# A change to a kernel

A Trainium2 kernel in raw Bass. Each change is traced through the code before it is run; then its result is given, and at the end why.

## The inputs

From the reference program:

~~~python
kernel_name = 'mk_adj_preln_d4_adj_r2_e67ba2'
~~~

The reference program's inputs, by name, type and shape:

~~~text
x: float32 [4096, 128]
adj: float32 [4096, 4096]
L0_gnn_W1: float32 [128, 256]
L0_gnn_b1: float32 [256]
L0_gnn_W2: float32 [256, 128]
L0_gnn_b2: float32 [128]
L1_gnn_beta: float32 [1]
L2_gnn_W: float32 [2, 128, 64]
L2_gnn_a_self: float32 [2, 64]
L2_gnn_a_neigh: float32 [2, 64]
L2_gnn_bias: float32 [128]
L3_gnn_W: float32 [4, 128, 128]
L3_gnn_a_src: float32 [4, 128]
L3_gnn_a_tgt: float32 [4, 128]
~~~

## The kernel

This version passes the check below. Parts that the changes do not touch are left out, as marked.

~~~python
from contextlib import ExitStack
import numpy as np
import concourse.bass as bass
import concourse.mybir as mybir
F32 = mybir.dt.float32
F16 = mybir.dt.float16
I32 = mybir.dt.int32
ALU = mybir.AluOpType
ACT = mybir.ActivationFunctionType
X_AXIS = mybir.AxisListType.X
P = 128
N = 4096
D = 128
HID = 256
NT = N // P
BANK = 512
TPB = BANK // P
NCH = N // BANK
NQ = 4
QT = NT // NQ
H2, DH2 = 2, 64
H3 = 4
# ... lines 23 to 35 left out
def ts(i, n):
    return slice(i * n, (i + 1) * n)
# ... lines 38 to 46 left out
def row_tiles(dram):
    return dram.rearrange("(t p) d -> p t d", p=P)
# ... lines 49 to 86 left out
def transpose_rows_pe(nc, pe, rows, banks, identity, done, taken, ready=None):
    for c in range(NCH):
        if c >= len(banks):
            pe.wait_ge(taken, c - len(banks) + 1)
        if ready is not None and c % (NCH // NQ) == 0:
            pe.wait_ge(ready, c // (NCH // NQ) + 1)
        for s in range(TPB):
            last = nc.tensor.transpose(banks[c % len(banks)][:, ts(s, P)], rows(c * TPB + s), identity)
        last.then_inc(done, 1)
# ... lines 96 to 105 left out
        def _(pool):
            pool.sem_clear(range(first, end))
X_IN = "".join(f"x_in{q} " for q in range(NQ))
def sems(nc, mem, phase, names):
    return {n: mem.enter_context(nc.semaphore(f"{phase}_{n}")) for n in names.split()}
def layer0_features(nc, g, x_dram):
    with ExitStack() as mem:
        x = mem.enter_context(nc.sbuf_tensor("l0_x", [P, NT, D], F32))
        sq = mem.enter_context(nc.sbuf_tensor("l0_sq", [P, NT, D], F32))
        mean, var, inv = (mem.enter_context(nc.sbuf_tensor(f"l0_{n}", [P, NT], F32)) for n in ("mean", "var", "inv"))
        s = sems(nc, mem, "l0", X_IN + "ident zeroed centered squared var std rows tangent norm2 norm chain")
        h = g.rows
        block = mem.enter_context(nc.Block())
        @block.sync
        def _(sp):
            load_rows(nc, sp, x, x_dram, s)
        @block.gpsimd
        def _(pool):
            nc.gpsimd.memset(g.ones[:, :], 1.0).then_inc(s["ident"], 1)
            nc.gpsimd.memset(g.identity[:, :], 0.0).then_inc(s["zeroed"], 1)
            pool.wait_ge(s["zeroed"], 1)
            nc.gpsimd.affine_select(out=g.identity[:, :], in_=g.identity[:, :], compare_op=ALU.not_equal,
                                    fill=1.0, base=0, pattern=[[-1, P]], channel_multiplier=1).then_inc(s["ident"], 1)
# ... lines 129 to 145 left out
        def _(act):
            layer_norm_act(nc, act, s, h, sq, var)
            squares_act(nc, act, s, "tangent", h, sq)
            act.wait_ge(s["norm2"], 1)
            nc.scalar.activation(var[:, :], var[:, :], ACT.Sqrt).then_inc(s["norm"], 1)
def layer0_aggregate(nc, g, adj, adj_t):
    GR = BANK // P
    NG = NT // GR
# ... lines 154 to 158 left out
    BANKS = 4
    with ExitStack() as mem:
        blk = [mem.enter_context(nc.sbuf_tensor(f"a_adj{c}", [P, GR, CHT * P], F32)) for c in range(NLOAD)]
        out = [mem.enter_context(nc.sbuf_tensor(f"a_out{c}", [P, STT, BANK], F32)) for c in range(SLOTS)]
        tp = [mem.enter_context(nc.psum_tensor(f"a_tp{b}", [P, BANK], F32)) for b in range(BANKS)]
        acc = mem.enter_context(nc.psum_tensor("a_acc", [P, BANK], F32))
# ... lines 165 to 167 left out
        block = mem.enter_context(nc.Block())
# ... lines 169 to 175 left out
        def _(sp):
            def load(grp, c):
                src = adj_v[grp] if isinstance(grp, int) else adj_v[bass.ds(grp, 1)].rearrange("o p s j -> (o p) s j")
                sp.dma_start(blk[c][:, :, :], src[:, :, ts(c, CHT * P)]).then_inc(loaded[c], 16)
            def stores(grp, c):
                for q in (2 * c, 2 * c + 1):
                    sp.wait_ge(s["multiplied"], grp * NT + (q + 1) * STT)
                    sp.dma_start(adj_t_v[q, :, :, columns(grp)], out[q % SLOTS][:, :, :]).then_inc(stored[q % SLOTS], 16)
            for c in range(NLOAD):
                load(0, c)
            with sp.Fori(0, NG - 1) as grp:
                for c in range(NLOAD):
                    stores(grp, c)
                    load(grp + 1, c)
            for c in range(NLOAD):
                stores(NG - 1, c)
            for c in range(SLOTS):
                sp.wait_ge(stored[c], 16 * NG * NST // SLOTS)
        @block.tensor
        def _(pe):
            def copied(grp, jt, ahead):
                return grp * (NT // 2) + (jt - ahead) // 2 + 1
            def group(grp, first):
                for jt in range(NT + 1):
                    if jt < NT:
# ... lines 201 to 204 left out
                        for r in range(GR):
                            last = nc.tensor.transpose(tp[jt % BANKS][:, ts(r, P)],
# ... lines 207 to 234 left out
        def _(act):
            copies(act, nc.scalar.copy, 0, s["copied_act"])
        @block.vector
        def _(dve):
            copies(dve, nc.vector.tensor_copy, 1, s["copied_dve"])
def layer0_combine(nc, g, w1, b1, w2, b2, x_dram, x1_dram):
    HM = HID // P
    with ExitStack() as mem:
        agg = mem.enter_context(nc.sbuf_tensor("c_agg", [P, NT, D], F32))
        sq = mem.enter_context(nc.sbuf_tensor("c_sq", [P, NT, D], F32))
        x = mem.enter_context(nc.sbuf_tensor("c_x", [P, NT, D], F32))
        w1_sb = mem.enter_context(nc.sbuf_tensor("c_w1", [P, HID], F32))
        w2_sb = mem.enter_context(nc.sbuf_tensor("c_w2", [P, HM, D], F32))
        b1_sb = mem.enter_context(nc.sbuf_tensor("c_b1", [P, HM], F32))
        b2_sb = mem.enter_context(nc.sbuf_tensor("c_b2", [P, 1, D], F32))
        hid = [[mem.enter_context(nc.sbuf_tensor(f"c_hid{b}{m}", [P, BANK], F32)) for m in range(HM)] for b in range(2)]
        mean, n, inv, e, cosh = (mem.enter_context(nc.sbuf_tensor(f"c_{k}", [P, NT], F32)) for k in ("mean", "n", "inv", "e", "cosh"))
        banks = [mem.enter_context(nc.psum_tensor(f"c_bank{b}", [P, BANK], F32)) for b in range(2 * HM)]
        mlp = [mem.enter_context(nc.psum_tensor(f"c_mlp{b}", [P, BANK], F32)) for b in range(2)]
# ... lines 254 to 257 left out
        block = mem.enter_context(nc.Block())
        @block.sync
        def _(sp):
            sp.dma_start(x[:, :, :], row_tiles(x_dram)).then_inc(s["x_in"], 16)
            sp.dma_start(w1_sb[:, :], w1).then_inc(s["weights"], 16)
            sp.dma_start(w2_sb[:, :, :], w2.rearrange("(m p) d -> p m d", p=P)).then_inc(s["weights"], 16)
            with nc.allow_non_contiguous_dma("two columns of biases"):
                sp.dma_start(b1_sb[:, :], b1.rearrange("(m p) -> p m", p=P)).then_inc(s["weights"], 16)
            sp.dma_start(b2_sb[:, 0, :], b2.partition_broadcast(P)).then_inc(s["weights"], 16)
            for q in range(NQ):
                sp.wait_ge(s["added"], (q + 1) * CPQ)
                sp.dma_start(row_tiles(x1_dram)[:, ts(q, QT), :], x[:, ts(q, QT), :]).then_inc(s["x_out"], 16)
            sp.wait_ge(s["x_out"], 16 * NQ)
        @block.tensor
        def _(pe):
# ... lines 273 to 283 left out
            def output(c):
# ... lines 285 to 287 left out
                for r in range(TPB):
                    for m in range(HM):
                        last = nc.tensor.matmul(mlp[c % 2][:, ts(r, D)], hid[c % 2][m][:, ts(r, P)], w2_sb[:, m, :],
# ... lines 291 to 329 left out
        def _(dve):
            link = Link(dve, s["chain"])
            for q in range(NQ):
                last = sum_squares_dve(nc, dve, s, q, 0, sq, n)
# ... lines 334 to 344 left out
            for q in range(NQ):
                last = sum_squares_dve(nc, dve, s, q, NQ, sq, n)
# ... lines 347 to 371 left out
            for c in range(NCH):
                dve.wait_ge(s["mlp"], c + 1)
                part = x[:, ts(c, TPB), :].rearrange("p t d -> p (t d)")
                nc.vector.tensor_tensor(part, mlp[c % 2][:, :], part, ALU.add).then_inc(s["added"], 1)
# ... lines 376 to 383 left out
def layer1_features(nc, g, beta, left_dram):
    with ExitStack() as mem:
        sq = mem.enter_context(nc.sbuf_tensor("f1_sq", [P, NT, D], F32))
        left = mem.enter_context(nc.sbuf_tensor("f1_left", [P, NT, 2, P], F16))
        n, log, inv = (mem.enter_context(nc.sbuf_tensor(f"f1_{k}", [P, NT], F32)) for k in ("n", "log", "inv"))
        half_beta, share, inv_step = (mem.enter_context(nc.sbuf_tensor(f"f1_{k}", [P, 1], F32))
                                      for k in ("half_beta", "share", "inv_step"))
        tp = [mem.enter_context(nc.psum_tensor(f"f1_tp{b}", [P, BANK], F32)) for b in range(4)]
        lp = [mem.enter_context(nc.psum_tensor(f"f1_lp{b}", [P, BANK], F32)) for b in range(4)]
# ... lines 393 to 395 left out
        block = mem.enter_context(nc.Block())
        @block.sync
        def _(sp):
            sp.dma_start(half_beta[:, :], beta.partition_broadcast(P)).then_inc(s["beta_in"], 16)
            for q in range(NQ):
                sp.wait_ge(s["low"], (q + 1) * (NCH // NQ))
                sp.dma_start(left_dram[:, ts(q, QT), :, :], left[:, ts(q, QT), :, :]).then_inc(s["left_out"], 16)
            sp.wait_ge(s["left_out"], 16 * NQ)
        @block.vector
        def _(dve):
            link = Link(dve, s["chain"])
            scale_dve(nc, dve, link, s, h, var)
            for q in range(NQ):
                last = sum_squares_dve(nc, dve, s, q, 0, sq, n)
# ... lines 410 to 435 left out
        def _(act):
            root_act(nc, act, s, var)
            squares_act(nc, act, s, "rows", h, sq)
            act.wait_ge(s["norm2"], 1)
            nc.scalar.activation(n[:, :], n[:, :], ACT.Sqrt).then_inc(s["norm"], 1)
            act.wait_ge(s["clamped"], 1)
            nc.scalar.activation(log[:, :], n[:, :], ACT.Ln).then_inc(s["log"], 1)
            for c in range(NCH):
                act.wait_ge(s["transposed"], c + 1)
                nc.scalar.copy(g.unit_hi[:, ts(c, BANK)], tp[c % 4][:, :]).then_inc(s["high"], 1)
                nc.scalar.activation(left[:, ts(c, TPB), 0, :], tp[c % 4][:, :].rearrange("p (t c) -> p t c", t=TPB),
                                     ACT.Identity, scale=share[:, :]).then_inc(s["high"], 1)
            transpose_rows_act(nc, act, lambda c: g.log_row[:, ts(c, BANK)], lp, s["spread"], s["spread_out"])
        @block.tensor
        def _(pe):
            transpose_rows_pe(nc, pe, lambda t: sq[:, t, :], tp, g.identity[:, :], s["transposed"], s["low"], s["unit"])
            pe.wait_ge(s["log"], 1)
            for c in range(NCH):
                if c >= len(lp):
                    pe.wait_ge(s["spread_out"], c - len(lp) + 1)
                for r in range(TPB):
                    t = c * TPB + r
                    last = nc.tensor.matmul(lp[c % len(lp)][:, ts(r, P)], log[:, t:t + 1].to_broadcast([P, P]),
                                            g.identity[:, :], start=True, stop=True)
                last.then_inc(s["spread"], 1)
def layer2_features(nc, g, x_dram, w, a_self, a_neigh):
    with ExitStack() as mem:
        x = mem.enter_context(nc.sbuf_tensor("f2_x", [P, NT, D], F32))
        sq = mem.enter_context(nc.sbuf_tensor("f2_sq", [P, NT, D], F32))
        h = mem.enter_context(nc.sbuf_tensor("f2_h", [P, NT, D], F32))
        h_t = mem.enter_context(nc.sbuf_tensor("f2_ht", [P, N], F32))
        mean, var = (mem.enter_context(nc.sbuf_tensor(f"f2_{k}", [P, NT], F32)) for k in ("mean", "var"))
        w_sb = mem.enter_context(nc.sbuf_tensor("f2_w", [P, D + H2], F32))
# ... lines 469 to 472 left out
        tp = [mem.enter_context(nc.psum_tensor(f"f2_tp{b}", [P, BANK], F32)) for b in range(4)]
# ... lines 474 to 476 left out
        block = mem.enter_context(nc.Block())
# ... lines 478 to 482 left out
        def _(sp):
            load_rows(nc, sp, x, x_dram, s)
            sp.dma_start(w_sb[:, 0:D].rearrange("p (h d) -> p h d", h=H2), w.rearrange("h f d -> f h d")).then_inc(s["w_in"], 16)
            sp.dma_start(a_sb[:, 0, :], a_self.rearrange("h d -> (h d)").partition_broadcast(P)).then_inc(s["w_in"], 16)
            sp.dma_start(a_sb[:, 1, :], a_neigh.rearrange("h d -> (h d)").partition_broadcast(P)).then_inc(s["w_in"], 16)
        @block.vector
        def _(dve):
            link = Link(dve, s["chain"])
            layer_norm_dve(nc, dve, link, s, x, h, sq, mean, var)
            dve.wait_ge(s["w_in"], 48)
            for k, dst in ((0, w_sb[:, D:D + H2]), (1, w_neigh[:, :])):
                link(nc.vector.tensor_tensor(wa[:, k, :], w_sb[:, 0:D], a_sb[:, k, :], ALU.mult))
                link(nc.vector.tensor_reduce(dst, wa[:, k, :].rearrange("p (h d) -> p h d", h=H2), X_AXIS, ALU.add))
            for k in range(H2):
                nc.vector.tensor_scalar(w_neigh_all[:, k, :], g.ones[:, :], w_neigh[:, k:k + 1], None,
                                        ALU.mult).then_inc(s["weights"], 1)
            dve.wait_ge(s["projected"], NCH)
            nc.vector.tensor_copy(g.self_col[:, :, :], ps_self[:, :, :])
            spread_out(dve, nc.vector.tensor_copy, 1, s["spread_dve"])
        @block.scalar
        def _(act):
            layer_norm_act(nc, act, s, h, sq, var)
            transpose_rows_act(nc, act, lambda c: h_t[:, ts(c, BANK)], tp, s["transposed"], s["copied"])
            transpose_rows_act(nc, act, lambda c: g.rows[:, ts(c, TPB), :].rearrange("p t d -> p (t d)"), tp,
                               s["projected"], s["projected_out"])
            spread_out(act, nc.scalar.copy, 0, s["spread_act"])
        @block.tensor
        def _(pe):
            transpose_rows_pe(nc, pe, lambda t: h[:, t, :], tp, g.identity[:, :], s["transposed"], s["copied"], s["rows"])
            pe.wait_ge(s["weights"], H2)
            for c in range(NCH):
# ... lines 514 to 516 left out
                for r in range(TPB):
                    t = c * TPB + r
                    nc.tensor.matmul(ps_self[:, t, :], h_t[:, ts(t, P)], w_sb[:, D:D + H2], start=True, stop=True)
                    last = nc.tensor.matmul(tp[c % 4][:, ts(r, P)], h_t[:, ts(t, P)], w_sb[:, 0:D], start=True, stop=True)
# ... lines 521 to 528 left out
def masked_attention(nc, g, layer, adj, x_dram, x_next_dram, bias=None, left_dram=None):
    heads = 1 if layer == 1 else H2
    UN = 4
    RT = UN // heads
# ... lines 533 to 535 left out
    TPN = 2 if layer == 1 else 4
    TB = NT // TPB
    EX = 1 if layer == 1 else 2
# ... lines 539 to 541 left out
    with ExitStack() as mem:
# ... lines 543 to 547 left out
        part = sb("part", [P, N])
# ... lines 549 to 553 left out
        inv = sb("inv", [P, 2, UN])
        spare = sb("spare", [P, 1])
        tp = [psum(f"tp{b}", [P, TPB, P]) for b in range(TPN)]
# ... lines 557 to 563 left out
        else:
            sums = sb("sums", [P, UN])
            val, low, bias_sb = sb("val", [P, RT, D]), sb("low", [P, RT, D]), sb("bias", [P, D])
# ... lines 567 to 569 left out
        block = mem.enter_context(nc.Block())
# ... lines 571 to 589 left out
        def _(sp):
            def load(k, slot):
                src = adj_v[k] if isinstance(k, int) else adj_v[bass.ds(k, 1)].rearrange("o p j -> (o p) j")
                sp.dma_start(adj_sb[slot][:, :], src).then_inc(adj_in[slot], 16)
            if layer == 2:
                sp.dma_start(bias_sb[:, :], bias.partition_broadcast(P)).then_inc(s["bias_in"], 16)
            def load_left(k, b):
                src = left_dram[:, k, :, :] if isinstance(k, int) else \
# ... lines 598 to 612 left out
        def _(pool):
            def load(r):
                pool.dma_start(xg[:, :, :], row_tile(x_dram, RT * r, RT)).then_inc(s["x_in"], 16)
            def store(r):
                pool.wait_ge(s["x_ready"], r + 1)
                pool.dma_start(row_tile(x_next_dram, RT * r, RT), xg[:, :, :]).then_inc(s["x_out"], 16)
                pool.wait_ge(s["x_out"], (r + 1) * 16)
            load(0)
            with pool.Fori(0, NR - 1) as r:
                store(r)
                load(r + 1)
            store(NR - 1)
        @block.tensor
        def _(pe):
            def products(k, r, u, c):
# ... lines 628 to 634 left out
                for part, (lhs, rhs) in enumerate(((hi, g.unit_hi), (hi, g.unit_lo), (lo, g.unit_hi))):
                    for q in range(2):
                        last = nc.tensor.matmul(ps_s[c % 2][:, ts(q, BANK)], lhs, rhs[:, ts(2 * c + q, BANK)],
                                                start=(part == 0), stop=(part == 2))
                last.then_inc(s["products"], 1)
            def transposes(k, u, b):
# ... lines 641 to 646 left out
                for r in range(TPB):
                    last = nc.tensor.transpose(tp[b % TPN][:, r, :], score[u % 2][:, ts(b * TPB + r, P)], g.identity[:, :])
                last.then_inc(s["transposed"], 1)
            def values(k, r, u, first, n):
# ... lines 651 to 660 left out
                for jt in range(half * NT // 2 + first, half * NT // 2 + first + n):
                    cols = slice(0, D) if layer == 1 else ts(pair, DH2)
# ... lines 663 to 666 left out
            def rows_back(r):
# ... lines 668 to 671 left out
                for t in range(RT):
                    last = nc.tensor.transpose(ps_rows[:, ts(t, P)], out_t[:, ts(t, P)], g.identity[:, :])
                last.then_inc(s["rows"], 1)
            def slot(k, r, u):
# ... lines 676 to 700 left out
        def _(act):
            def gate(k):
                if not live(k, NU):
                    return
                row = slice(k, k + 1) if isinstance(k, int) else bass.ds(k, 1)
# ... lines 706 to 709 left out
            def softmax(k, u, r):
# ... lines 711 to 715 left out
                for x in range(EX):
                    cols = score[u % 2][:, ts(x, N // EX)]
# ... lines 718 to 737 left out
            def elu_exp(r):
                if live(r, NR):
                    act.wait_ge(s["lowered"], r + 1)
                    nc.scalar.activation(low[:, :, :], low[:, :, :], ACT.Exp).then_inc(s["elu_exp"], 1)
            def slot(k, r, u):
# ... lines 743 to 754 left out
        def _(dve):
# ... lines 756 to 758 left out
            def invert(r):
                if live(r, NR):
                    dve.wait_ge(s["exped"], (r + 1) * UN * EX)
                    if EX == 2:
                        nc.vector.tensor_tensor(sums[:, :], total[:, 0, :], total[:, 1, :],
                                                ALU.add).then_inc(s["summed_up"], 1)
                        dve.wait_ge(s["summed_up"], r + 1)
                        nc.vector.reciprocal(inverse(r, slice(0, UN)), sums[:, :]).then_inc(s["inv"], 1)
                    else:
                        nc.vector.reciprocal(inverse(r, slice(0, UN)), total[:, 0, :]).then_inc(s["inv"], 1)
            def finish(r):
                if not live(r, NR):
                    return
                dve.wait_ge(s["x_in"], (r + 1) * 16)
                dve.wait_ge(s["inv"], r + 1)
                dve.wait_ge(s["rows"], r + 1)
                for t in range(RT):
                    for h in range(heads):
                        cols = slice(h * D // heads, (h + 1) * D // heads)
                        u = h * RT + t
                        rows = ps_rows[:, t * P + cols.start:t * P + cols.stop]
                        if layer == 1:
                            last = nc.vector.scalar_tensor_tensor(xg[:, t, cols], rows, inverse(r, slice(u, u + 1)), xg[:, t, cols],
                                                                  ALU.mult, ALU.add)
                        else:
                            last = nc.vector.scalar_tensor_tensor(val[:, t, cols], rows, inverse(r, slice(u, u + 1)), bias_sb[:, cols],
                                                                  ALU.mult, ALU.add)
                last.then_inc(s["rows_read"], 1)
                dve.wait_ge(s["rows_read"], r + 2)
                if layer == 1:
                    nc.vector.memset(spare[:, :], 0.0).then_inc(s["x_ready"], 1)
                else:
                    nc.vector.tensor_scalar(low[:, :, :], val[:, :, :], 0.0, None, ALU.min).then_inc(s["lowered"], 1)
            def finish_elu(r):
                if not live(r, NR):
                    return
                dve.wait_ge(s["elu_exp"], r + 1)
                nc.vector.scalar_tensor_tensor(val[:, :, :], val[:, :, :], 0.0, low[:, :, :],
                                               ALU.max, ALU.add).then_inc(s["valued"], 1)
                dve.wait_ge(s["valued"], r + 1)
                nc.vector.scalar_tensor_tensor(xg[:, :, :], val[:, :, :], -1.0, xg[:, :, :],
                                               ALU.add, ALU.add).then_inc(s["x_ready"], 1)
            def scores(k, r, u):
# ... lines 802 to 804 left out
                if layer == 1 or u < 2:
                    dve.wait_ge(adj_in[u % 2], (r * 2 + u // 2 + 1) * 16 if layer == 1 else (r + 1) * 16)
                    nc.vector.tensor_scalar(mask[:, :], mask[:, :], 1.0, g.mask_step[:, :] if layer == 1 else NEG,
                                            ALU.subtract, ALU.mult).then_inc(s["masks"], 1)
                if layer == 1:
                    dve.wait_ge(s["part_ready"], k + 1)
                    for c in range(NS):
                        dve.wait_ge(s["products"], k * NS + c + 1)
                        nc.vector.scalar_tensor_tensor(part[:, ts(c, SCH)], part[:, ts(c, SCH)], 1.0, ps_s[c % 2][:, :],
                                                       ALU.add, ALU.mult).then_inc(s["gated"], 1)
                    dve.wait_ge(s["gated"], (k + 1) * NS)
                    dve.wait_ge(s["masks"], k + 1)
                else:
                    h, col = u // 2, RT * r + u % 2
                    this = slice(col, col + 1) if isinstance(col, int) else bass.ds(col, 1)
                    if not (isinstance(k, int) and k == 0):
                        dve.wait_ge(s["masked"], k)
                    nc.vector.tensor_scalar(part[:, :], g.neigh_row[:, h, :],
                                            g.self_col[:, this, h], None, ALU.add).then_inc(s["gated"], 1)
                    dve.wait_ge(s["gated"], k + 1)
                    dve.wait_ge(s["masks"], RT * r + u % 2 + 1)
                if not (isinstance(k, int) and k < 2):
                    dve.wait_ge(s["transposed"], (k - 1) * TB)
                nc.vector.memset(spare[:, :], 0.0)
                nc.vector.tensor_tensor_reduce(out=score[u % 2][:, :], in0=part[:, :], in1=mask[:, :], scale=-1.0,
                                               scalar=HIGHEST, op0=ALU.add, op1=ALU.min,
                                               accum_out=neg_top[:, u:u + 1]).then_inc(s["masked"], 1)
                if layer == 1:
                    dve.wait_ge(s["masked"], k + 1)
                    nc.vector.tensor_scalar(top_step[:, u:u + 1], neg_top[:, u:u + 1], g.step[:, :], None,
                                            ALU.mult).then_inc(s["topped"], 1)
            def slot(k, r, u):
                if u == 1:
                    invert(r - 1)
# ... lines 839 to 846 left out
            rounds(dve, slot)
def layer3_features(nc, g, x_dram, w, a_src, a_tgt, proj_dram, src_dram):
    BUFS = 6
    with ExitStack() as mem:
        x = mem.enter_context(nc.sbuf_tensor("f3_x", [P, NT, D], F32))
        sq = mem.enter_context(nc.sbuf_tensor("f3_sq", [P, NT, D], F32))
        h = mem.enter_context(nc.sbuf_tensor("f3_h", [P, NT, D], F32))
        mean, var = (mem.enter_context(nc.sbuf_tensor(f"f3_{k}", [P, NT], F32)) for k in ("mean", "var"))
        w_sb = mem.enter_context(nc.sbuf_tensor("f3_w", [P, H3, D], F32))
        a_sb = mem.enter_context(nc.sbuf_tensor("f3_a", [P, 2, H3, D], F32))
        wa = mem.enter_context(nc.sbuf_tensor("f3_wa", [P, 2, H3, D], F32))
        w_a = mem.enter_context(nc.sbuf_tensor("f3_w_a", [P, 2, H3], F32))
        proj = [mem.enter_context(nc.sbuf_tensor(f"f3_proj{b}", [P, H3 * D], F32)) for b in range(BUFS)]
        src_cols = mem.enter_context(nc.sbuf_tensor("f3_src_cols", [P, H3, NT], F32))
        src = mem.enter_context(nc.sbuf_tensor("f3_src", [H3 * NT, P], F32))
        tp = [mem.enter_context(nc.psum_tensor(f"f3_tp{b}", [P, BANK], F32)) for b in range(4)]
        ps_score = mem.enter_context(nc.psum_tensor("f3_ps_score", [P, NT, 2, H3], F32))
        ps_src = mem.enter_context(nc.psum_tensor("f3_ps_src", [H3 * NT, P], F32))
        s = sems(nc, mem, "f3", X_IN + "w_in centered squared var std chain rows weights transposed copied scored "
                                "src_cols src_rows src_copied projected out_act out_dve src_stored")
        stored = [mem.enter_context(nc.semaphore(f"f3_stored{b}")) for b in range(BUFS)]
        def projections_out(eng, copy, odd, out):
            for t in range(odd, NT, 2):
# ... lines 870 to 872 left out
                copy(proj[t % BUFS][:, :], tp[t % 4][:, :]).then_inc(out, 1)
        block = mem.enter_context(nc.Block())
        @block.sync
        def _(sp):
            load_rows(nc, sp, x, x_dram, s)
            sp.dma_start(w_sb[:, :, :], w.rearrange("h f o -> f h o")).then_inc(s["w_in"], 16)
            for k, a in ((0, a_src), (1, a_tgt)):
                sp.dma_start(a_sb[:, k, :, :].rearrange("p h o -> p (h o)"),
                             a.rearrange("h o -> (h o)").partition_broadcast(P)).then_inc(s["w_in"], 16)
            for t in range(NT):
                sp.wait_ge((s["out_act"], s["out_dve"])[t % 2], t // 2 + 1)
                sp.dma_start(proj_dram[ts(t, P), :], proj[t % BUFS][:, :]).then_inc(stored[t % BUFS], 16)
            sp.wait_ge(s["src_copied"], 1)
            sp.dma_start(src_dram.rearrange("h (t p) -> (h t) p", p=P), src[:, :]).then_inc(s["src_stored"], 16)
            sp.wait_ge(s["src_stored"], 16)
            for b in range(BUFS):
                sp.wait_ge(stored[b], 16 * len(range(b, NT, BUFS)))
        @block.vector
        def _(dve):
# ... lines 892 to 894 left out
            for k in range(2):
                link(nc.vector.tensor_tensor(wa[:, k, :, :], w_sb[:, :, :], a_sb[:, k, :, :], ALU.mult))
                nc.vector.tensor_reduce(w_a[:, k, :], wa[:, k, :, :], X_AXIS, ALU.add).then_inc(s["weights"], 1)
# ... lines 898 to 901 left out
            nc.vector.tensor_scalar(g.tgt_sloped[:, :, :], targets, SLOPE, None, ALU.mult)
            dve.wait_ge(s["src_rows"], 1)
            nc.vector.tensor_copy(src[:, :], ps_src[:, :]).then_inc(s["src_copied"], 1)
            projections_out(dve, nc.vector.tensor_copy, 1, s["out_dve"])
        @block.scalar
        def _(act):
            layer_norm_act(nc, act, s, h, sq, var)
            transpose_rows_act(nc, act, lambda c: g.h_t[:, ts(c, BANK)], tp, s["transposed"], s["copied"])
            projections_out(act, nc.scalar.copy, 0, s["out_act"])
        @block.tensor
        def _(pe):
            transpose_rows_pe(nc, pe, lambda t: h[:, t, :], tp, g.identity[:, :], s["transposed"], s["copied"], s["rows"])
            pe.wait_ge(s["weights"], 2)
            pe.wait_ge(s["copied"], NCH)
            for t in range(NT):
                last = nc.tensor.matmul(ps_score[:, t, :, :].rearrange("p k h -> p (k h)"), g.h_t[:, ts(t, P)],
                                        w_a[:, :, :].rearrange("p k h -> p (k h)"), start=True, stop=True)
            last.then_inc(s["scored"], 1)
            pe.wait_ge(s["src_cols"], 1)
            nc.tensor.transpose(ps_src[:, :], src_cols[:, :, :].rearrange("p h t -> p (h t)"), g.identity[:, :]).then_inc(s["src_rows"], 1)
            for t in range(NT):
                if t >= 4:
# ... lines 924 to 947 stand in the diff
        proj_v = proj_dram.rearrange("(q t p) (h o) -> h q p t o", t=UN, p=P, h=H3)
        def heads_and_groups(eng, head):
            head(0, True)
            with eng.Fori(1, H3) as h:
                head(h, False)
        @block.sync
        def _(sp):
            def load(k, slot):
# ... lines 956 to 985 stand in the diff
                rows = proj_v[h, q] if isinstance(h, int) and isinstance(q, int) else \
                    proj_v[(slice(h, h + 1) if isinstance(h, int) else bass.ds(h, 1)),
                           (slice(q, q + 1) if isinstance(q, int) else bass.ds(q, 1))].rearrange("a b p t o -> (a b p) t o")
                pool.dma_start(v[:, slot, :, :], rows).then_inc(s["v_in"], 16)
# ... lines 990 to 995 stand in the diff
                pool.wait_ge(s["v_in"], g_at * 16)
                rows = proj_v[(slice(h, h + 1) if isinstance(h, int) else bass.ds(h, 1)),
                              bass.ds(q, 1)].rearrange("a b p t o -> (a b p) t o")
                pool.dma_start(v[:, bass.ds(q % 2, 1), :, :].rearrange("p a t o -> p (a t) o"), rows).then_inc(s["v_in"], 16)
            with pool.Fori(2, NG) as q:
                group(0, q)
            with pool.Fori(1, H3) as h:
                with pool.Fori(0, NG) as q:
                    group(h, q)
        @block.tensor
        def _(pe):
            def group(h, q, first_head, first_group):
                for u in range(UN):
                    k = h * NT + q * UN + u
                    begin = first_group and u == 0
                    pe.wait_ge(s["scaled"], k + 1)
                    for c in range(NCH):
                        if begin and not first_head:
                            pe.wait_ge(s["taken"], (h - 1) * NCH + c + 1)
                        if first_group:
                            mm = nc.tensor.matmul(ps[:, c, :], scaled[u][:, :], e[u][:, ts(c, BANK)],
                                                  start=begin, stop=False, skip_group_check=True)
                        else:
# ... lines 1019 to 1031 stand in the diff
                                     accum_out=total[:, u:u + 1]).then_inc(s["exped"], 1)
            def group(h, q, first_head, first_group):
                for u in range(UN):
# ... lines 1035 to 1085 stand in the diff
                    dve.wait_ge(adj_in[u % 2], (k // 2 + 1) * 16 if isinstance(k, int) else
                                (h * (NT // 2) + q * (UN // 2) + u // 2 + 1) * 16)
                    dve.wait_ge(s["sloped"], k + 1)
                    start = first_head and first_group
                    col = g.tgt[:, :, :].rearrange("p h t -> p (h t)")
                    col = col[:, k:k + 1] if start else col[:, bass.ds(k, 1)]
# ... lines 1092 to 1148 stand in the diff
    src = nc.dram_tensor("src", [H3, N], F32, kind="Internal").ap()
    left = nc.dram_tensor("left", [P, NT, 2, P], F16, kind="Internal").ap()
    x1, x2, x3 = (nc.dram_tensor(f"x{k}", [N, D], F32, kind="Internal").ap() for k in (1, 2, 3))
    first_sem = next_semaphore(nc)
    with ExitStack() as mem:
        g = Shared()
        g.identity = mem.enter_context(nc.sbuf_tensor("identity", [P, P], F32))
        g.ones = mem.enter_context(nc.sbuf_tensor("ones", [P, P], F32))
        with nc.sbuf_tensor("rows", [P, NT, D], F32) as rows, nc.sbuf_tensor("var", [P, NT], F32) as var:
            g.rows, g.var = rows, var
            layer0_features(nc, g, x)
            with nc.sbuf_tensor("agg_t", [P, N], F32) as agg_t:
                g.agg_t = agg_t
                layer0_aggregate(nc, g, adj, adj_t)
                layer0_combine(nc, g, w["L0_gnn_W1"], w["L0_gnn_b1"], w["L0_gnn_W2"], w["L0_gnn_b2"], x, x1)
            with ExitStack() as m1:
                g.unit_hi = m1.enter_context(nc.sbuf_tensor("unit_hi", [P, N], F16))
                g.unit_lo = m1.enter_context(nc.sbuf_tensor("unit_lo", [P, N], F16))
                g.log_row = m1.enter_context(nc.sbuf_tensor("log_row", [P, N], F32))
                g.half_log = m1.enter_context(nc.sbuf_tensor("half_log", [P, NT], F32))
                g.step = m1.enter_context(nc.sbuf_tensor("step", [P, 1], F32))
                g.neg_step = m1.enter_context(nc.sbuf_tensor("neg_step", [P, 1], F32))
                g.mask_step = m1.enter_context(nc.sbuf_tensor("mask_step", [P, 1], F32))
                layer1_features(nc, g, w["L1_gnn_beta"], left)
                masked_attention(nc, g, 1, adj, x1, x2, left_dram=left)
            clear_semaphores(nc, first_sem, next_semaphore(nc))
            with ExitStack() as m2:
                g.neigh_row = m2.enter_context(nc.sbuf_tensor("neigh_row", [P, H2, N], F32))
                g.self_col = m2.enter_context(nc.sbuf_tensor("self_col", [P, NT, H2], F32))
                layer2_features(nc, g, x2, w["L2_gnn_W"], w["L2_gnn_a_self"], w["L2_gnn_a_neigh"])
                masked_attention(nc, g, 2, adj, x2, x3, bias=w["L2_gnn_bias"])
# ... lines 1180 to 1189 stand in the diff
    import numpy as _np
    import concourse.bacc as _bacc
    from concourse import mybir as _mybir
    from concourse.bass_utils import run_bass_kernel_spmd as _run
    nc = _bacc.Bacc("TRN2", target_bir_lowering=False, num_devices=1)
    arrays, args = {}, {}
    for name in _INS:
        a = _np.ascontiguousarray(inputs[name])
        arrays[f"in_{name}_dram"] = a
        args[name] = nc.dram_tensor(f"in_{name}_dram", a.shape, _mybir.dt.from_np(a.dtype), kind="ExternalInput").ap()
    out = nc.dram_tensor("out_0_dram", (N, D), _mybir.dt.float32, kind="ExternalOutput").ap()
    build(nc, args["x"], args["adj"], args, out)
    r = _run(nc, [arrays], core_ids=[0])
    return r.results[0]["out_0_dram"]
~~~

## The check

Each version is built for the chip and then run in the instruction-level simulator with its race detector on. The run must end, and the outputs must be finite and agree with the reference within bounds. A version can fail by a data race, a semaphore race, a deadlock, NaN or inf, wrong values, a read of memory that it has not written, or a refusal by the build. The simulator fills memory that was never written with NaN and refuses most reads of bytes that still belong to an earlier tile.

## Change 1, to the kernel above

~~~diff
--- before.py
+++ after.py
@@ -924,24 +924,26 @@
                     pe.wait_ge((s["out_act"], s["out_dve"])[t % 2], (t - 4) // 2 + 1)
                 nc.tensor.matmul(tp[t % 4][:, :], g.h_t[:, ts(t, P)], w_sb[:, :, :].rearrange("p h o -> p (h o)"),
                                  start=True, stop=True).then_inc(s["projected"], 1)
-def layer3_attention(nc, g, adj_t, proj_dram, src_dram):
+def layer3_attention(nc, g, adj_t, proj_dram, src_dram, x_dram, out):
     UN = 4
     NG = NT // UN
+    PIECE = N // (NT // 2)
+    SRC_IN = 16 * NT // 2
     with ExitStack() as mem:
         src = mem.enter_context(nc.sbuf_tensor("e_src", [P, 2, N], F32))
         adj_sb = [mem.enter_context(nc.sbuf_tensor(f"e_adj{b}", [P, N], F32)) for b in range(2)]
         e = [mem.enter_context(nc.sbuf_tensor(f"e_e{b}", [P, N], F32)) for b in range(UN)]
         v = mem.enter_context(nc.sbuf_tensor("e_v", [P, 2, UN, D], F32))
         scaled = [mem.enter_context(nc.sbuf_tensor(f"e_scaled{b}", [P, D], F32)) for b in range(UN)]
-        val = mem.enter_context(nc.sbuf_tensor("e_val", [P, N], F32))
+        x = mem.enter_context(nc.sbuf_tensor("e_x", [P, NT, D], F32))
         low = mem.enter_context(nc.sbuf_tensor("e_low", [P, N], F32))
-        acc = g.acc
+        acc = mem.enter_context(nc.sbuf_tensor("e_acc", [P, N], F32))
         neg_top, total, inv = (mem.enter_context(nc.sbuf_tensor(f"e_{k}", [P, UN], F32))
                                     for k in ("neg_top", "total", "inv"))
         spare = mem.enter_context(nc.sbuf_tensor("e_spare", [P, 1], F32))
         ps = mem.enter_context(nc.psum_tensor("e_ps", [P, NCH, BANK], F32))
         s = sems(nc, mem, "e", "src_in v_in sloped leaky masked exped inv scaled multiplied taken lowered elu_exp "
-                               "valued acc_ready")
+                               "acc_ready x_in turned x_ready x_out")
         adj_in = [mem.enter_context(nc.semaphore(f"e_adj_in{b}")) for b in range(2)]
         block = mem.enter_context(nc.Block())
         adj_v = adj_t.rearrange("(k p) i -> k p i", p=P)
@@ -956,30 +958,37 @@
                 src_ap = adj_v[k] if isinstance(k, int) else adj_v[bass.ds(k, 1)].rearrange("o p i -> (o p) i")
                 sp.dma_start(adj_sb[slot][:, :], src_ap).then_inc(adj_in[slot], 16)
             def load_src(h, slot):
-                row = src_dram[h:h + 1, :] if isinstance(h, int) else src_dram[bass.ds(h, 1), :]
-                sp.dma_start(src[:, slot, :], row.rearrange("o n -> (o n)").partition_broadcast(P)).then_inc(s["src_in"], 16)
+                sp.dma_start(src[:, slot, :], src_dram[h, :].partition_broadcast(P)).then_inc(s["src_in"], 16)
+            def src_piece(h, m):
+                row = src_dram[h] if isinstance(h, int) else src_dram[bass.ds(h, 1), :].rearrange("o n -> (o n)")
+                slot = h % 2
+                to = src[:, slot, :] if isinstance(h, int) else src[:, bass.ds(slot, 1), :].rearrange("p o n -> p (o n)")
+                cols = slice(m * PIECE, (m + 1) * PIECE) if isinstance(m, int) else bass.ds(m * PIECE, PIECE)
+                sp.dma_start(to[:, cols], row[cols].partition_broadcast(P)).then_inc(s["src_in"], 16)
             load_src(0, 0)
             load(0, 0)
             load(1, 1)
-            sp.wait_ge(s["src_in"], 16)
-            load_src(1, 1)
-            for k in range(2, NT):
-                sp.wait_ge(s["masked"], k - 1)
-                load(k, k % 2)
+            src_piece(1, 0)
+            with sp.Fori(1, NT // 2) as m:
+                for b in range(2):
+                    sp.wait_ge(s["masked"], m * 2 + b - 1)
+                    load(m * 2 + b, b)
+                src_piece(1, m)
             def head(h, last):
-                if not last:
-                    sp.wait_ge(s["leaky"], h * NT)
-                    sp.wait_ge(s["src_in"], (h + 1) * 16)
-                    slots = src[:, bass.ds((h + 1) % 2, 1), :].rearrange("p o n -> p (o n)")
-                    sp.dma_start(slots, src_dram[bass.ds(h + 1, 1), :].rearrange("o n -> (o n)").partition_broadcast(P)
-                                 ).then_inc(s["src_in"], 16)
                 with sp.Fori(0, NT // 2) as m:
                     for b in range(2):
                         sp.wait_ge(s["masked"], h * NT + m * 2 + b - 1)
                         load(m * 2 + b, b)
+                    if not last:
+                        sp.wait_ge(s["leaky"], h * NT)
+                        src_piece(h + 1, m)
             with sp.Fori(1, H3 - 1) as h:
                 head(h, False)
             head(H3 - 1, True)
+            for c in range(NCH):
+                sp.wait_ge(s["x_ready"], c + 1)
+                sp.dma_start(row_tiles(out)[:, ts(c, TPB), :], x[:, ts(c, TPB), :]).then_inc(s["x_out"], 16)
+            sp.wait_ge(s["x_out"], 16 * NCH)
         @block.gpsimd
         def _(pool):
             def load(h, q, slot):
@@ -990,6 +999,7 @@
             load(0, 0, 0)
             pool.wait_ge(s["v_in"], 16)
             load(0, 1, 1)
+            pool.dma_start(x[:, :, :], row_tiles(x_dram)).then_inc(s["x_in"], 16)
             def group(h, q):
                 g_at = h * NG + q
                 pool.wait_ge(s["scaled"], g_at * UN - UN)
@@ -1019,13 +1029,29 @@
                             mm = nc.tensor.matmul(ps[:, c, :], scaled[u][:, :], e[u][:, ts(c, BANK)],
                                                   start=False, stop=(u == UN - 1), skip_group_check=True)
                     mm.then_inc(s["multiplied"], 1)
+                    if first_group and u in (1, 2):
+                        for c in range((u - 1) * NCH // 2, u * NCH // 2):
+                            nc.tensor.matmul(ps[:, c, :], g.identity[:, :], g.h_t[:, ts(c, BANK)],
+                                             start=False, stop=False, skip_group_check=True)
             def head(h, first):
                 group(h, 0, first, True)
                 with pe.Fori(1, NG) as q:
                     group(h, q, first, False)
             heads_and_groups(pe, head)
+            for c in range(NCH):
+                pe.wait_ge(s["taken"], (H3 - 1) * NCH + c + 1)
+                pe.wait_ge(s["acc_ready"], H3 + c + 1)
+                for r in range(TPB):
+                    last = nc.tensor.transpose(ps[:, c, ts(r, P)], acc[:, ts(c * TPB + r, P)], g.identity[:, :])
+                last.then_inc(s["turned"], 1)
         @block.scalar
         def _(act):
+            def scale(h, q, k, u):
+                act.wait_ge(s["v_in"], (h * NG + q + 1) * 16)
+                act.wait_ge(s["inv"], k + 1)
+                rows = v[:, q % 2, u, :] if isinstance(q, int) else \
+                    v[:, bass.ds(q % 2, 1), u, :].rearrange("p o d -> p (o d)")
+                nc.scalar.activation(scaled[u][:, :], rows, ACT.Identity, scale=inv[:, u:u + 1]).then_inc(s["scaled"], 1)
             def softmax(k, u):
                 act.wait_ge(s["masked"], k + 1)
                 nc.scalar.activation(e[u][:, :], e[u][:, :], ACT.Exp, scale=-1.0, bias=neg_top[:, u:u + 1],
@@ -1035,51 +1061,58 @@
                     k = h * NT + q * UN + u
                     start = first_head and first_group
                     if first_group and u == 0:
-                        act.wait_ge(s["src_in"], (h + 1) * 16)
+                        act.wait_ge(s["src_in"], 16 + h * SRC_IN)
                     if not start:
                         act.wait_ge(s["multiplied"], k - UN + 1)
                     col = g.tgt_sloped[:, :, :].rearrange("p h t -> p (h t)")
                     col = col[:, k:k + 1] if start else col[:, bass.ds(k, 1)]
                     row = src[:, 0, :] if first_head else src[:, bass.ds(h % 2, 1), :].rearrange("p o n -> p (o n)")
                     nc.scalar.activation(e[u][:, :], row, ACT.Identity, scale=SLOPE, bias=col).then_inc(s["sloped"], 1)
+                    if u >= 2:
+                        scale(h, q, k - 2, u - 2)
+                    elif not start:
+                        if first_group:
+                            scale(h - 1, NG - 1, k - 2, u + 2)
+                        else:
+                            scale(h, q - 1, k - 2, u + 2)
                     if not (start and u == 0):
                         softmax(k - 1, (u - 1) % UN)
+                    if first_group and u == 1 and not first_head:
+                        act.wait_ge(s["acc_ready"], h)
+                        act.wait_ge(s["multiplied"], h * NT)
+                        for c in range(NCH):
+                            lower(c)
                     if first_group and u == UN - 1 and not first_head:
-                        elu_exp(h - 1)
-            def elu_exp(h):
-                act.wait_ge(s["lowered"], h + 1)
-                nc.scalar.activation(low[:, :], low[:, :], ACT.Exp).then_inc(s["elu_exp"], 1)
+                        act.wait_ge(s["lowered"], h * NCH)
+                        nc.scalar.activation(low[:, :], low[:, :], ACT.Exp, scale=-1.0).then_inc(s["elu_exp"], 1)
+            def lower(c):
+                nc.scalar.activation(low[:, ts(c, BANK)], ps[:, c, :], ACT.Relu, scale=-1.0).then_inc(s["lowered"], 1)
             def head(h, first):
                 group(h, 0, first, True)
                 with act.Fori(1, NG) as q:
                     group(h, q, first, False)
             heads_and_groups(act, head)
+            scale(H3 - 1, NG - 1, H3 * NT - 2, UN - 2)
             softmax(H3 * NT - 1, UN - 1)
-            elu_exp(H3 - 1)
+            scale(H3 - 1, NG - 1, H3 * NT - 1, UN - 1)
+            act.wait_ge(s["acc_ready"], H3)
+            act.wait_ge(s["multiplied"], H3 * NT)
+            for c in range(NCH + 1):
+                if c < NCH:
+                    lower(c)
+                if c:
+                    act.wait_ge(s["lowered"], (H3 - 1) * NCH + c)
+                    part = low[:, ts(c - 1, BANK)]
+                    nc.scalar.activation(part, part, ACT.Exp, scale=-1.0).then_inc(s["elu_exp"], 1)
         @block.vector
         def _(dve):
-            def scale(h, q, k, u):
+            def invert(k, u):
                 dve.wait_ge(s["exped"], k + 1)
                 nc.vector.reciprocal(inv[:, u:u + 1], total[:, u:u + 1]).then_inc(s["inv"], 1)
-                dve.wait_ge(s["v_in"], (h * NG + q + 1) * 16)
-                dve.wait_ge(s["inv"], k + 1)
-                rows = v[:, q % 2, u, :] if isinstance(q, int) else \
-                    v[:, bass.ds(q % 2, 1), u, :].rearrange("p o d -> p (o d)")
-                nc.vector.tensor_scalar(scaled[u][:, :], rows, inv[:, u:u + 1], None, ALU.mult).then_inc(s["scaled"], 1)
-            def take(h):
-                dve.wait_ge(s["multiplied"], (h + 1) * NT)
-                for c in range(NCH):
-                    nc.vector.tensor_tensor(val[:, ts(c, BANK)], ps[:, c, :], g.h_t[:, ts(c, BANK)],
-                                            ALU.add).then_inc(s["taken"], 1)
-            def lower(h):
-                dve.wait_ge(s["taken"], (h + 1) * NCH)
-                nc.vector.tensor_scalar(low[:, :], val[:, :], 0.0, None, ALU.min).then_inc(s["lowered"], 1)
-            def add_elu(h):
-                dve.wait_ge(s["elu_exp"], h + 1)
-                nc.vector.scalar_tensor_tensor(val[:, :], val[:, :], 0.0, low[:, :], ALU.max, ALU.add).then_inc(s["valued"], 1)
-                dve.wait_ge(s["valued"], h + 1)
-                dve.wait_ge(s["acc_ready"], h + 1)
-                nc.vector.scalar_tensor_tensor(acc[:, :], val[:, :], -1.0, acc[:, :], ALU.add, ALU.add).then_inc(s["acc_ready"], 1)
+            def take(h, c):
+                dve.wait_ge(s["lowered"], h * NCH + c + 1)
+                part = acc[:, ts(c, BANK)]
+                nc.vector.scalar_tensor_tensor(part, ps[:, c, :], 0.0, part, ALU.max, ALU.add).then_inc(s["taken"], 1)
             def group(h, q, first_head, first_group):
                 for u in range(UN):
                     k = h * NT + q * UN + u
@@ -1092,57 +1125,44 @@
                     row = src[:, 0, :] if first_head else src[:, bass.ds(h % 2, 1), :].rearrange("p o n -> p (o n)")
                     nc.vector.scalar_tensor_tensor(e[u][:, :], row, col, e[u][:, :], ALU.add, ALU.max).then_inc(s["leaky"], 1)
                     dve.wait_ge(s["leaky"], k + 1)
-                    boundary = first_group and not first_head
-                    if boundary and u == 1:
-                        take(h - 1)
-                    if boundary and u == 2:
-                        lower(h - 1)
                     if first_head and first_group and u == 0:
                         nc.vector.memset(spare[:, :], 0.0)
-                    elif u > 0:
-                        scale(h, q, k - 1, u - 1)
-                    elif first_group:
-                        scale(h - 1, NG - 1, k - 1, UN - 1)
                     else:
-                        scale(h, q - 1, k - 1, UN - 1)
+                        invert(k - 1, (u - 1) % UN)
                     nc.vector.tensor_tensor_reduce(out=e[u][:, :], in0=e[u][:, :], in1=adj_sb[u % 2][:, :], scale=-1.0,
                                                    scalar=HIGHEST, op0=ALU.add, op1=ALU.min,
                                                    accum_out=neg_top[:, u:u + 1]).then_inc(s["masked"], 1)
+                    if first_group and not first_head and u == 1:
+                        dve.wait_ge(s["acc_ready"], h)
+                        for c in range(NCH):
+                            take(h - 1, c)
                 if first_group and not first_head:
-                    add_elu(h - 1)
+                    dve.wait_ge(s["elu_exp"], h)
+                    dve.wait_ge(s["taken"], h * NCH)
+                    nc.vector.scalar_tensor_tensor(acc[:, :], low[:, :], -1.0, acc[:, :], ALU.add, ALU.add).then_inc(s["acc_ready"], 1)
             def head(h, first):
                 group(h, 0, first, True)
                 with dve.Fori(1, NG) as q:
                     group(h, q, first, False)
             nc.vector.memset(acc[:, :], 0.0).then_inc(s["acc_ready"], 1)
             heads_and_groups(dve, head)
-            scale(H3 - 1, NG - 1, H3 * NT - 1, UN - 1)
-            take(H3 - 1)
-            lower(H3 - 1)
-            add_elu(H3 - 1)
-def layer3_output(nc, g, x_dram, out):
-    with ExitStack() as mem:
-        x = mem.enter_context(nc.sbuf_tensor("o_x", [P, NT, D], F32))
-        tp = [mem.enter_context(nc.psum_tensor(f"o_tp{b}", [P, BANK], F32)) for b in range(4)]
-        s = sems(nc, mem, "o", "x_in transposed added x_out")
-        block = mem.enter_context(nc.Block())
-        @block.sync
-        def _(sp):
-            sp.dma_start(x[:, :, :], row_tiles(x_dram)).then_inc(s["x_in"], 16)
-            for c in range(NCH):
-                sp.wait_ge(s["added"], c + 1)
-                sp.dma_start(row_tiles(out)[:, ts(c, TPB), :], x[:, ts(c, TPB), :]).then_inc(s["x_out"], 16)
-            sp.wait_ge(s["x_out"], 16 * NCH)
-        @block.tensor
-        def _(pe):
-            transpose_rows_pe(nc, pe, lambda t: g.acc[:, ts(t, P)], tp, g.identity[:, :], s["transposed"], s["added"])
-        @block.vector
-        def _(dve):
+            invert(H3 * NT - 1, UN - 1)
+            dve.wait_ge(s["acc_ready"], H3)
             dve.wait_ge(s["x_in"], 16)
-            for c in range(NCH):
-                dve.wait_ge(s["transposed"], c + 1)
-                part = x[:, ts(c, TPB), :].rearrange("p t d -> p (t d)")
-                nc.vector.scalar_tensor_tensor(part, tp[c % 4][:, :], 1.0 / H3, part, ALU.mult, ALU.add).then_inc(s["added"], 1)
+            for c in range(NCH + 3):
+                if c < NCH:
+                    take(H3 - 1, c)
+                if 1 <= c <= NCH:
+                    dve.wait_ge(s["elu_exp"], H3 - 1 + c)
+                    dve.wait_ge(s["taken"], (H3 - 1) * NCH + c)
+                    part = acc[:, ts(c - 1, BANK)]
+                    nc.vector.scalar_tensor_tensor(part, low[:, ts(c - 1, BANK)], -1.0, part,
+                                                   ALU.add, ALU.add).then_inc(s["acc_ready"], 1)
+                if c >= 3:
+                    m = c - 3
+                    dve.wait_ge(s["turned"], m + 1)
+                    part = x[:, ts(m, TPB), :].rearrange("p t d -> p (t d)")
+                    nc.vector.scalar_tensor_tensor(part, ps[:, m, :], 1.0 / H3, part, ALU.mult, ALU.add).then_inc(s["x_ready"], 1)
 def build(nc, x, adj, w, out):
     adj_t = nc.dram_tensor("adj_t", [N, N], F32, kind="Internal").ap()
     proj = nc.dram_tensor("proj", [N, H3 * D], F32, kind="Internal").ap()
@@ -1180,10 +1200,8 @@
         g.h_t = mem.enter_context(nc.sbuf_tensor("h_t", [P, N], F32))
         g.tgt = mem.enter_context(nc.sbuf_tensor("tgt", [P, H3, NT], F32))
         g.tgt_sloped = mem.enter_context(nc.sbuf_tensor("tgt_sloped", [P, H3, NT], F32))
-        g.acc = mem.enter_context(nc.sbuf_tensor("acc", [P, N], F32))
         layer3_features(nc, g, x3, w["L3_gnn_W"], w["L3_gnn_a_src"], w["L3_gnn_a_tgt"], proj, src)
-        layer3_attention(nc, g, adj_t, proj, src)
-        layer3_output(nc, g, x3, out)
+        layer3_attention(nc, g, adj_t, proj, src, x3, out)
 _INS = ['x', 'adj', 'L0_gnn_W1', 'L0_gnn_b1', 'L0_gnn_W2', 'L0_gnn_b2', 'L1_gnn_beta', 'L2_gnn_W', 'L2_gnn_a_self',
         'L2_gnn_a_neigh', 'L2_gnn_bias', 'L3_gnn_W', 'L3_gnn_a_src', 'L3_gnn_a_tgt']
 def kernel(**inputs):
~~~

### Trace

1. Hunks in order.
 - `layer3_attention` gains `x_dram, out`, `PIECE = 256`, `SRC_IN = 256`. `e_val` becomes `e_x`, and `acc` becomes local. Semaphores x_in, turned, x_ready and x_out come in, valued goes.
 - Sync queue: `src` rows for heads 1 to 3 arrive in 16 pieces each on `src_in`. The waits on `src_in` go. Output stores are added.
 - Pool queue: one load of `x`.
 - Tensor: identity matmuls add `g.h_t` into `ps`. Final transposes of `acc` go into `ps`.
 - Scalar: takes over `scale`, and `lower` reads `ps` into `low`.
 - Vector: `invert`, `take` from `ps` straight into `acc`, and a tail with a pipelined finish.
 - `layer3_output` and `g.acc` go.

2. Space. `e_x` is NT*D*4 = 16 KiB per partition, as `e_val` was. `acc` is still 16 KiB, only scoped differently. The peak of this phase does not grow. `ps` is 8 banks of 2 KiB, the whole PSUM, and the transposes reuse it.

3. Can the scalar queue's take-over of `scale` stall? At k=0 and 1 nothing is scaled. At k=2, `scale(0,0,0,0)` waits `inv` >= 1, which the vector queue gives in iteration k=1 after `exped` >= 1, and softmax(0) was issued at k=1. At k=4, u=0, `scale(h, q-1, 2, 2)` needs `inv` >= 3, given at vector iteration 3. The wait `multiplied` >= k-3 at k=4 asks 1, and `scaled` 1 came at k=2. The last two scales, 126 and 127, follow the loop, each after its inverse can be made. No cycle here.

4. Is `scaled[u]` or `inv[u]` overwritten early? `scale` of k runs after the wait `multiplied` >= (k+2)-3 = k-1, and the old reader k-4 needs only k-3. For 127 the last wait was `multiplied` >= 124, exactly product 123 finished. `invert` of k waits `exped` k+1, and softmax(k) is queued after scale(k-1), so `inv[u]` of k-4 has been read. `v` is guarded by `scaled` >= g_at*4-4: at g_at=2 that is 4, all of group 0. Closed.

5. Head boundary, h=1. Scalar at u=1: scale of k-2 = 31, softmax(32), then waits `acc_ready` >= 1 (the memset) and `multiplied` >= 32, reachable since scaled 32 was just supplied. `lower(c)` reads bank c. Vector after masking u=1 runs `take(0, c)` on `lowered` >= c+1. Tensor's first product of head 1 into bank c waits `taken` >= c+1. Each bank passes Scalar, Vector, Tensor in turn, while the others are on different banks, so no PSUM collision. The next use of `low` at h=2 waits `acc_ready` >= 2, made by the final add at boundary 1, which read `low`. The exponential waits `lowered` >= h*8, and the add waits `elu_exp` >= h and `taken` >= h*8. These counts agree.

6. Identity matmuls. After u=1 banks 0 to 3 and after u=2 banks 4 to 7 receive `g.identity` transposed times `h_t`, which is h_t, with `start=False`. The u=0 product set the bits on all 128 partitions and 512 columns, so this accumulates, and later products' `multiplied` counts cover them. Values: Relu(-ps) = -min(ps,0), Exp with scale -1 gives exp(min), `take` adds max(ps,0), and the add puts exp-1. This matches ELU.

7. Tail. `acc_ready` is 1 + 3 boundaries = 4 = H3. `elu_exp` is 3 before the tail, and for c=1 Vector asks 3+1, met by the first piece. Tensor's bank c waits `taken` >= 24+c+1 and `acc_ready` >= 4+c+1. Vector reads bank m after `turned` >= m+1. Stores wait `x_ready` c+1. At the last trip c=10, m=7. `x` is loaded whole before use by `x_in` >= 16. Nothing is missing, and no wait is for a count nobody makes.

8. Sync queue loads. Totals: one whole row gives 16, then 16 pieces for head 1, 16 in head(1) for head 2, 16 in head(2) for head 3. Act asks 16, 272, 528, 784 for h = 0, 1, 2, 3, so the totals match. Slot reuse: pieces of h+1 overwrite slot (h+1)%2, last read by head h-1, and `sp.wait_ge(s["leaky"], h * NT)` covers both Vector's and, through sloped, Scalar's reads. Piece columns run from 0 to 15*256+256 = 4096. Bounds hold.

9. Whose increments meet the act wait for 16? The old text had `sp.wait_ge(s["src_in"], 16)` between `load_src(0, 0)` and `load_src(1, 1)`. The new text issues `load_src(0, 0)`, two adjacency loads, then `src_piece(1, 0)` with no wait on `src_in`. Both row transfers raise the same semaphore by 16 and may be in flight together. Scalar's first instruction waits only `src_in` >= 16 (16 + 0*256). The Trainium skill's DMA page says that a DMA's engines post their increments one by one, that completion is not FIFO per issuing engine, and that two in-flight DMAs sharing a semaphore let a lower wait pass before the first has landed. So 12 counts of the row plus 4 of the piece satisfy it, and `src[:, 0, :]` is read incomplete. Does another wait lie between? The adjacency loads use `adj_in[0]` and `adj_in[1]`, and the first `masked` wait comes after `src_piece(1, 0)`. For m=1, b=0 it asks `masked` >= 1, too late for that piece. Nothing orders it.

10. Is the same shape at later heads? In head(1) the only gate before pieces of head 2 is `leaky` >= 32. That says head 0 was consumed, not that the head 1 pieces landed. The removed `sp.wait_ge(s["src_in"], (h + 1) * 16)` did that. Act's wait for 272 can be helped by head 2's pieces. Same fault, again at 528.

11. Other shared DMA semaphores: `x_out` is awaited only at its full total 128. `v_in` keeps `pool.wait_ge(s["v_in"], 16)` and the per-group wait. `x_in` has one DMA. None repeats the fault.

12. Weighing: arithmetic, banks, buffers and counts come out consistent. The fault is the shared `src_in` threshold, met first at the opening wait of the scalar queue and structural whatever the timing. The read of `src` it fails to protect is its consequence, so the forecast is a semaphore race rather than a plain data race.

Verdict before the run: it fails with a semaphore race (chance of passing: 7 in 100).

### Result

The version failed with a semaphore race.

~~~text
SemaphoreRace: Activation (I-7462) waits for semaphore $111 e_src_in >= 16, which can be met by SP (I-6951) (incremented it to 16) and also by SP (I-6954) (incremented it to 32): on hardware the wait may pass after either.
~~~

## Trying a fix

Steps 9 and 10 found this: I-7462 waits for `e_src_in` >= 16, counting I-6951, while the uncounted I-6954 may bring the remainder. A repair must order each next head's first piece after the counted increments; sync-queue waits at 16, 272 and 528 do so.

~~~diff
--- before.py
+++ after.py
@@ -969,4 +969,5 @@
             load(0, 0)
             load(1, 1)
+            sp.wait_ge(s["src_in"], 16)
             src_piece(1, 0)
             with sp.Fori(1, NT // 2) as m:
@@ -976,4 +977,6 @@
                 src_piece(1, m)
             def head(h, last):
+                if not last:
+                    sp.wait_ge(s["src_in"], 16 + h * SRC_IN)
                 with sp.Fori(0, NT // 2) as m:
                     for b in range(2):
~~~

The first piece of each later head now follows the full count that Scalar awaits: 16, 272 or 528. All counted transfers are issued earlier on the sync queue, so the new waits cannot close a cycle, and the pieces stay split. No space is added. The remaining risk is a second fault hidden behind this one, perhaps at a head boundary or in the tail; recounting both found none. Chance of passing: 88 in 100.

The patched version passed the check.

The pass confirms that the two sync waits end the reported race, and no second fault shows; the patched version was not run on a chip. It cures the fault and keeps the pieces. It gives up the overlap of row 0 with the first piece, and in heads 1 and 2 the loop's adjacency loads now wait too. Waiting beside `leaky` would let the two loads of the first trip go out before the wait; the later loads already follow `masked` >= 33 or 65, which come after Scalar's wait for 272 or 528. The try's "must" is too strict: ordering each of these first pieces after Scalar's own wait, for example by `masked` >= 1, 33 and 65, would also remove the race (not run). The hunks were not tested apart.

## Why change 1 failed

By the Trainium skill's DMA page, a DMA's engines count separately and completion is not FIFO per issuing engine. A threshold is therefore safe only where further increments are ordered after the wait, or after all the increments that it counts. Before the change, sync-queue waits at 16 and `(h + 1) * 16` preceded each further row load. A chip could compute scores from stale source values (not run).

The trace in hindsight. The forecast was right, by the real cause, and step 9 decided it. One statement in step 10 is false, though its finding stands: `leaky` is not the only gate before head 2's pieces. Each piece also follows `masked` waits, which ask at most 32 before the first piece but 33 and 34 before the second. `masked` >= 33 comes after Scalar's wait for head 1, so only the first piece of head 2 can help meet 272, and likewise only the first of head 3 can help meet 528. Step 10's second fault is not shown by the message, which stops at the first. The code supports it for the first piece of heads 2 and 3: neither `leaky` nor `masked` >= 32 or 64 follows Scalar's wait for head 1 or 2. The patched version does not have it, because its sync queue awaits 272 and 528 before those pieces.

To carry over. When a change splits a DMA into pieces or drops a wait between DMAs on one semaphore, check for each threshold below the total that no later DMA on that semaphore can be issued until the waiting engine has passed it, or until all the increments that it counts have arrived.
